# A change to a kernel

A Trainium2 kernel in raw Bass. Each change is traced through the code before it is run; then its result is given, and at the end why.

## The inputs

The reference program's inputs, by name, type and shape:

~~~text
x: float32 [3125, 128]
src: int32 [103125]
dst: int32 [103125]
edge_attr_16: float32 [103125, 16]
edge_weight: float32 [103125]
L0_gnn_W_enc: float32 [128, 128]
L0_gnn_b_enc: float32 [128]
L0_gnn_bn_gamma: float32 [128]
L0_gnn_bn_beta: float32 [128]
L0_gnn_bn_mean: float32 [128]
L0_gnn_bn_var: float32 [128]
L0_gnn_W1: float32 [128, 128]
L0_gnn_b1: float32 [128]
L0_gnn_W2: float32 [128, 128]
L0_gnn_b2: float32 [128]
L1_gnn_W_neigh: float32 [128, 128]
L1_gnn_W_self: float32 [128, 128]
L1_gnn_b_self: float32 [128]
L2_gnn_weights: float32 [5, 128, 128]
L2_gnn_biases: float32 [5, 128]
L2_gnn_edge_ws: float32 [5, 128, 16]
L2_gnn_edge_bs: float32 [5, 128]
L3_gnn_W: float32 [128, 128]
L3_gnn_edge_w: float32 [16, 128]
L3_gnn_b: float32 [128]
~~~

## The kernel

This version passes the check below. Parts that the changes do not touch are left out, as marked.

~~~python
from contextlib import ExitStack
import concourse.bass as bass
from concourse import mybir
import numpy as np
F32 = mybir.dt.float32
BF16 = mybir.dt.bfloat16
FP8 = mybir.dt.float8e4
I32 = mybir.dt.int32
ALU = mybir.AluOpType
ACT = mybir.ActivationFunctionType
AX = mybir.AxisListType
P = 128
N = 3125
NT = -(-N // P)
NP = NT * P
NLAST = N - (NT - 1) * P
E = 103125
EC = E // P
ET = EC + 1
ELAST = E - P * EC
EK = 16
EPS = 1e-5
SLOTS = 64
ROWS = E // SLOTS + 2
PAIRS = (NT + 1) // 2
COLS = PAIRS * P
CB = 8
CA_COUNT = 1
CA_WEIGHT = 2
CG = 16
CLAST = -(-NLAST // (2 * CG)) * 2 * CG
NGRP = ((PAIRS - 1) * P + CLAST) // CG
NBAT = NGRP * CG // CB
U = 8
NU = -(-ET // U)
ELU = E - (NU - 1) * U * P
WIN = 76
UB = 15
USTEP = 31
WOFF = 22
CH = 4
CHUNKS = [(c, min(CH, NT - c)) for c in range(0, NT, CH)]
GROUPS = [slice(a, b) for a, b in ((0, 1), (1, 3), (3, 7), (7, 13), (13, 19), (19, NT))]
NSG = len(GROUPS)
PK = EK + 2
GT = 5
NG = NT // GT
DUMP = NP
LN_STAGES = (2, 3, 8)
NONE, WEIGHT, ATTR, PROD = range(4)
def quick_constants():
    c = np.zeros((P, 4 * P), np.float32)
    c[:, 0:P] = np.eye(P)
    c[:, P:2 * P] = 1.0
    c[:, 2 * P:3 * P] = np.arange(P)[None, :]
    c[:, 3 * P:4 * P] = np.triu(np.ones((P, P)), 1)
    base = np.zeros((1, NU * U), np.float32)
    base[0] = np.repeat(USTEP * np.arange(NU) - WOFF, U)
    return {"c_quick": c, "c_base": base}
def dense_items():
    out = []
    for st, who in (("enc", "act"), ("gcn1", "act"), ("gcn2", "dve"), ("self", "dve")):
        out += [(st, c, w, who) for c, w in CHUNKS]
    out += [("neigh", 2 * q, min(2, NT - 2 * q), "dve") for q in range(PAIRS)]
    for l in range(5):
        out += [(f"edge{l}", c, w, "act" if l < 4 else "dve") for c, w in CHUNKS]
    out += [("last", c, w, "act") for c, w in CHUNKS]
    return out
def quick_program(nc, a, out, verdict, sems):
    with ExitStack() as ctx:
        def sb(name, shape, dt=F32):
            return ctx.enter_context(nc.sbuf_tensor("quick_" + name, shape, dt))
        def sem(name):
            return sems.enter_context(nc.semaphore("quick_" + name))
        const = sb("const", [P, 4 * P])
        ident, ones, iota, below = (const[:, i * P:(i + 1) * P] for i in range(4))
        A8 = sb("A8", [P, NT, NP], FP8)
        X = sb("X", [P, NT, P])
        T = sb("T", [P, NT, P])
        T3 = sb("T3", [P, NT, 3, P], BF16)
        PTc = sb("PTc", [P, 2, CH * P])
        W = sb("W", [P, 11, P])
        WEDGE = sb("WEDGE", [EK + 3, 5, P])
        big = sb("big", [P, 4 * NT * P])
        hot_low = sb("hot_low", [P, 2, CB * P], BF16)
        hot_high = sb("hot_high", [P, 2, 4, CB * NT], BF16)
        iota_b = sb("iota_b", [P, P], BF16)
        ident_b = sb("ident_b", [P, P], BF16)
        src_e = sb("src_e", [P, NU * U], I32)
        rel_e = sb("rel_e", [P, NU * U])
        dis_e = sb("dis_e", [P, NU * U])
        deg = sb("deg", [P, 10, NT])
        offs = sb("offs", [P, 8, NT])
        row_i = sb("row_i", [P, 3, NT], I32)
        stats = sb("stats", [P, NT, 6])
        mv = sb("mv", [P, NT, 2])
        sd = sb("sd", [P, 2, NT])
        flags = sb("flags", [P, 8 + NT])
        idx = sb("idx", [P, 3, U], I32)
        got = sb("got", [P, 3, U])
        zero_b = sb("zero_b", [1, 512], BF16)
        ones_b = sb("ones_b", [P, 1], BF16)
        root = sb("root", [P, 2, NT])
        DEG_IN, DEG_OUT1, DIS, DIS2, INV, DISSQ, DIS2SQ, SQ, SQ2, IN1 = range(10)
        work = A8[:, :, :].rearrange("p j n -> p (j n)")[:, 0:16 * NT * P].bitcast(F32)
        RAW = work[:, 0:2 * NT * P].bitcast(I32).rearrange("p (j s) -> p j s", j=NT)
        RAW_W = work[:, 0:2 * NT * P].rearrange("p (j s) -> p j s", j=NT)[:, :, 2 * SLOTS:4 * SLOTS]
        M1 = work[:, 2 * NT * P:3 * NT * P].rearrange("p (j s) -> p j s", j=NT)
        M2 = work[:, 3 * NT * P:4 * NT * P].rearrange("p (j s) -> p j s", j=NT)
        hist_hot = big[:, 0:3 * U * WIN // 2].bitcast(BF16).rearrange("p (b t w) -> p b t w", b=3, t=U)
        WRAW = big[:, 3800:4056].rearrange("p (b f) -> p b f", b=2)
        EWR = big[:, 4056:4136].rearrange("p (l k) -> p l k", l=5)
        rows = big[:, 4500:4500 + 4 * P].rearrange("p (r f) -> p r f", r=4)
        dst_p = big[:, 5050:5050 + ET].bitcast(I32)
        dst_n = big[:, 5860:5860 + ET].bitcast(I32)
        not_less = big[:, 6670:6670 + ET]
        count_row = big[0:1, 7500:7500 + NP]
        pos_i = big[0:NU, 1000:1000 + 2 * U * P].bitcast(I32).rearrange("p (a c) -> p a c", a=2)
        pos_f = T[0:NU, 0:2 * U, :].rearrange("p (a g) c -> p a (g c)", a=2)
        base = dis_e
        flat = T3[:, :, :, :].rearrange("p a b c -> p (a b c)")[:, 0:5 * 2 * PAIRS * SLOTS].rearrange(
            "p (k j s) -> p k j s", k=5, j=2 * PAIRS)
        wlists = T3[:, :, :, :].rearrange("p a b c -> p (a b c)")[:, 0:5 * COLS].rearrange("p (k m) -> p k m", k=5)
        t3_rest = T3[:, :, :, :].rearrange("p a b c -> p (a b c)")[:, 5 * COLS:]
        n_low = CA_WEIGHT * COLS // CB
        minus_low = t3_rest[:, 0:2 * n_low].bitcast(F32)
        squares = t3_rest[:, 2 * n_low:2 * n_low + CA_WEIGHT * P]
        lists = big[:, 0:5 * COLS // 2].bitcast(BF16).rearrange("p (k m) -> p k m", k=5)
        zero_i = big[0:3, 4200:4200 + 4 * SLOTS].bitcast(I32)
        bias = big[0:1, 11800:11800 + 4 * P].rearrange("p (r f) -> p r f", r=4)
        root_bn = big[:, 11284:11284 + 2 * P].rearrange("p (r f) -> p r f", r=2)
        bn = big[:, 10900:10900 + 3 * P].rearrange("p (r f) -> p r f", r=3)
        sq_row = big[0:1, 4500:4500 + NP]
        scratch = big[:, 7700:7700 + NP].bitcast(BF16).rearrange("p (b n) -> p b n", b=2)
        AW = big[:, :].rearrange("p (b j c) -> p b j c", b=4, j=NT)
        AUG = big[0:EK + 3, 0:NP]
        ea_u = big[:, NP:NP + 3 * P].rearrange("p (b t k) -> p b t k", b=3, t=U)
        eas = big[:, NP + 400:NP + 400 + 3 * 136].rearrange("p (b t k) -> p b t k", b=3, t=U)
        hot_d = big[:, NP + 900:NP + 900 + 3 * U * WIN].rearrange("p (b t w) -> p b t w", b=3, t=U)
        G = big[:, 2 * NP:2 * NP + 3 * U * P].rearrange("p (b t f) -> p b t f", b=3, t=U)
        EWB = big[:, 3 * NP:3 * NP + U * P].rearrange("p (t f) -> p t f", t=U)
        ea_t = big[:, 3 * NP + U * P:3 * NP + (U + 3) * P].rearrange("p (b c) -> p b c", b=3)
        b3_row = big[:, 3 * NP + 1500:3 * NP + 1500 + P]
        sum_t = T[:, :, :].rearrange("p j f -> p (j f)")
        ps = ctx.enter_context(nc.psum_tensor("quick_ps", [P, 8, 512], F32))
        psb = ps[:, :, :].rearrange("p b c -> p (b c)").bitcast(BF16).rearrange("p (b c) -> p b c", b=8)
        rows_d = nc.dram_tensor("quick_rows", [ROWS, 4 * SLOTS], I32).ap()
        dis_d = nc.dram_tensor("quick_dis", [NP, 1], F32).ap()
        roots_d = nc.dram_tensor("quick_roots", [3, NP], F32).ap()
        table_d = nc.dram_tensor("quick_table", [NP, P], F32).ap()
        wlist_d = nc.dram_tensor("quick_wlist", [P, 5, COLS], BF16).ap()
        loaded = sem("loaded")
        filled = sem("filled")
        pads_in = sem("pads_in")
        table_in = sem("table_in")
        pos_in = sem("pos_in")
        dst_in = sem("dst_in")
        pos_ready = sem("pos_ready")
        pos_turned = sem("pos_turned")
        turned_taken = sem("turned_taken")
        hist_ready = sem("hist_ready")
        hist_used = sem("hist_used")
        row_counted = sem("row_counted")
        ptr_ready = sem("ptr_ready")
        ptr_go = sem("ptr_go")
        w_turned = sem("w_turned")
        root_asked = sem("root_asked")
        root_done = sem("root_done")
        dve_done = sem("dve_done")
        rows_ready = sem("rows_ready")
        lists_in = sem("lists_in")
        flat_ready = sem("flat_ready")
        turn_ready = sem("turn_ready")
        turn_taken = sem("turn_taken")
        wl_out = sem("wl_out")
        wl_in = sem("wl_in")
        lows_ready = sem("lows_ready")
        squared = sem("squared")
        low_ready = sem("low_ready")
        high_ready = sem("high_ready")
        hot_ready = sem("hot_ready")
        hot_used = sem("hot_used")
        grp_free = sem("grp_free")
        adj_ready = sem("adj_ready")
# ... lines 185 to 190 left out
        dis_out = sem("dis_out")
        row_in = sem("row_in")
        p_ready = sem("p_ready")
        pt_ready = sem("pt_ready")
# ... lines 195 to 202 left out
        ea_taken = sem("ea_taken")
        dis_e_ready = sem("dis_e_ready")
        eas_ready = sem("eas_ready")
        unit_used = sem("unit_used")
# ... lines 207 to 226 left out
        ea_in = [sem(f"ea_in{r}") for r in range(3)]
        dis_got = [sem(f"dis_got{r}") for r in range(3)]
        rows_got = [sem(f"rows_got{r}") for r in range(3)]
        items = dense_items()
        NI = len(items)
# ... lines 232 to 236 left out
        def z_taken(k):
            who = items[k][3]
            return {"act": z_free_act, "dve": z_free_dve}[who], sum(i[3] == who for i in items[:k + 1])
        def before(k):
            return max((i for i in range(k) if place[i] % 2 == place[k] % 2), default=None)
        STAGES = list(first_item)
        SPLITS = ["gcn1", "gcn2", "edge0", "edge1", "edge2", "edge3", "edge4"]
        SOURCE = {"gcn1": "enc", "gcn2": "gcn1", "edge0": "neigh", "edge1": "edge0", "edge2": "edge1",
                  "edge3": "edge2", "edge4": "edge3"}
        def p_bank(k):
            return ps[:, place[k] % 2, :]
        def z_bank(k):
            return ps[:, 2 + place[k] % 2, :]
        def tiles_done_act(st):
            return sum(item_count[s] for s in STAGES[:STAGES.index(st) + 1] if items[first_item[s]][3] == "act")
        LOADED = [0]
        block = ctx.enter_context(nc.Block())
        @block.sync
        def _(sp):
            def load(dst, src, arrived=loaded):
                LOADED[0] += arrived is loaded
                return sp.dma_start(dst, src).then_inc(arrived, 16)
# ... lines 259 to 269 left out
            load(X[0:NLAST, NT - 1, :], a["x"][(NT - 1) * P:N, :])
            for i, n in enumerate(("L0_gnn_W_enc", "L0_gnn_W1", "L0_gnn_W2")):
                load(W[:, i, :], a[n])
            load(W[:, 4:9, :], a["L2_gnn_weights"].rearrange("l a b -> a l b"))
            load(W[:, 9, :], a["L3_gnn_W"])
            load(WRAW[:, 0, :], a["L1_gnn_W_neigh"])
            load(WRAW[:, 1, :], a["L1_gnn_W_self"])
            load(EWR[:, :, :], a["L2_gnn_edge_ws"].rearrange("l d e -> d l e"))
            load(WEDGE[EK:EK + 1, :, :], a["L2_gnn_edge_bs"].rearrange("(o l) d -> o l d", o=1))
            load(WEDGE[EK + 1:EK + 2, :, :], a["L2_gnn_biases"].rearrange("(o l) d -> o l d", o=1))
            load(WEDGE[EK + 2:EK + 3, :, :], a["L2_gnn_edge_bs"].rearrange("(o l) d -> o l d", o=1))
            for i, n in enumerate(("L0_gnn_b_enc", "L0_gnn_b1", "L0_gnn_b2", "L1_gnn_b_self")):
                load(bias[:, i, :], a[n].rearrange("(o d) -> o d", o=1))
            for i, n in enumerate(("L0_gnn_bn_gamma", "L0_gnn_bn_beta", "L0_gnn_bn_mean", "L0_gnn_bn_var")):
                load(rows[:, i, :], a[n].rearrange("(o d) -> o d", o=1).broadcast_to([P, P]))
            n_full = E // SLOTS
            rest = E - n_full * SLOTS
            src_d = a["src"]
            w_d = a["edge_weight"].bitcast(I32)
            load(rows_d[n_full - 1:ROWS, :], zero_i[:, :], pads_in)
            sp.wait_ge(pads_in, 16)
            for col, d in ((0, src_d), (2 * SLOTS, w_d)):
                load(rows_d[0:n_full, col:col + SLOTS], d[0:n_full * SLOTS].rearrange("(r s) -> r s", s=SLOTS), table_in)
                load(rows_d[0:n_full - 1, col + SLOTS:col + 2 * SLOTS],
                     d[SLOTS:n_full * SLOTS].rearrange("(r s) -> r s", s=SLOTS), table_in)
                tail = d[n_full * SLOTS:E].rearrange("(o s) -> o s", o=1)
                load(rows_d[n_full:n_full + 1, col:col + rest], tail, table_in)
                load(rows_d[n_full - 1:n_full, col + SLOTS:col + SLOTS + rest], tail, table_in)
            sp.wait_ge(sq_out, 1)
            sp.dma_start(roots_d[0:1, :].rearrange("o (j p) -> p (o j)", p=P), deg[:, SQ, :],
                         allow_slow_non_contiguous=True).then_inc(sq_in, 16)
            sp.wait_ge(sq_in, 16)
            sp.wait_ge(turn_taken, 10)
            sp.dma_start(sq_row, roots_d[0:1, :]).then_inc(sq_in, 16)
            sp.dma_start(wlist_d[:, :, :], lists[:, :, :]).then_inc(wl_out, 16)
            sp.wait_ge(dis_out, 1)
            sp.dma_start(dis_d.rearrange("(j p) o -> p (j o)", p=P), deg[:, DIS2, :],
                         allow_slow_non_contiguous=True).then_inc(row_in, 16)
            sp.dma_start(roots_d[1:2, :].rearrange("o (j p) -> p (o j)", p=P), deg[:, SQ2, :],
                         allow_slow_non_contiguous=True).then_inc(row_in, 16)
            sp.dma_start(roots_d[2:3, :].rearrange("o (j p) -> p (o j)", p=P), deg[:, DIS2, :],
                         allow_slow_non_contiguous=True).then_inc(row_in, 16)
            sp.wait_ge(p_ready, first_item["gcn2"] + item_count["gcn2"])
            sp.wait_ge(wl_out, 16)
            sp.dma_start(wlists[:, :, :], wlist_d[:, :, :]).then_inc(wl_in, 16)
            sp.wait_ge(p_ready, first_item["neigh"] + item_count["neigh"])
            sp.wait_ge(row_in, 48)
            sp.dma_start(AUG[EK + 1:EK + 3, :], roots_d[1:3, :]).then_inc(aug_rows, 16)
            sp.dma_start(b3_row, a["L3_gnn_b"].rearrange("(o d) -> o d", o=1).broadcast_to([P, P])).then_inc(aug_rows, 16)
            ea_d = a["edge_attr_16"]
            def unit(u, r, taken):
                sp.wait_ge(ea_taken, taken)
                sp.dma_start(ea_u[:, r, :, :], ea_d[bass.ds(u * (U * P), U * P), :].rearrange(
                    "(p t) k -> p t k", p=P)).then_inc(ea_in[r], 16)
            def all_units(base):
                with sp.Fori(0, NU // 3) as i:
                    for r in range(3):
                        unit(i * 3 + r, r, i * 3 + (r + 1 + base))
                unit(NU - 2, 0, NU - 2 + 1 + base)
                sp.wait_ge(ea_taken, NU + base)
                first, full = (NU - 1) * U * P, ELU // U
                sp.dma_start(ea_u[0:full, 1, :, :], ea_d[first:first + full * U, :].rearrange(
                    "(p t) k -> p t k", t=U)).then_inc(ea_in[1], 16)
                sp.dma_start(ea_u[full:full + 1, 1, 0:ELU - full * U, :], ea_d[first + full * U:E, :].rearrange(
                    "(p t) k -> p t k", p=1)).then_inc(ea_in[1], 16)
            all_units(0)
            sp.wait_ge(ewb_zero, 1)
            for t in range(U):
                sp.dma_start(EWB[t * EK:(t + 1) * EK, t, :], a["L3_gnn_edge_w"]).then_inc(ewb_zero, 16)
            for k in range(first_item["last"], NI):
                c, w = items[k][1:3]
                sp.wait_ge(*z_taken(k))
                sp.dma_start(table_d[c * P:(c + w) * P, :].rearrange("(j p) f -> p j f", p=P),
                             T[:, c:c + w, :]).then_inc(xw_out, 16)
# ... lines 344 to 349 left out
            sp.wait_ge(stored, 32)
        def wide(ap, n):
            return ap.unsqueeze(2).broadcast_to([ap.shape[0], ap.shape[1], n])
        def windows():
            step, over = USTEP * UB, WIN - USTEP
            copies, adds = [], []
            for b in range(-(-NU // UB)):
                lo = over if b else WOFF
                hi = min(step + over, NP - (step * b - WOFF))
                copies.append((b, lo, hi, step * b - WOFF + lo))
                if b:
                    adds.append((b, 0, over, step * b - WOFF))
            return copies, adds
        @block.gpsimd
        def _(pool):
            turns = [0]
            def fetch(k, r, u, out_of, table, arrived):
                pool.tensor_copy(idx[:, r, :], src_e[:, bass.ds(u * U, U)]).then_inc(pool_turn, 1)
                pool.wait_ge(pool_turn, k)
                gather(r, out_of, table, arrived)
            def gather(r, out_of, table, arrived):
                pool.sem_inc(scr, 1)
                for t in range(U):
                    pool.indirect_dma_start(out=out_of(r, t), out_offset=None, in_=table[:, :],
                                            in_offset=bass.IndirectOffsetOnAxis(ap=idx[:, r, t:t + 1], axis=0)
                                            ).then_inc(arrived[r], 16)
            pool.wait_ge(rows_ready, 1)
            pool.wait_ge(table_in, 8 * 16)
            for j in range(NT):
                pool.indirect_dma_start(out=RAW[:, j, :], out_offset=None, in_=rows_d[:, :],
                                        in_offset=bass.IndirectOffsetOnAxis(ap=row_i[:, 1, j:j + 1], axis=0)
                                        ).then_inc(lists_in, 16)
            pool.wait_ge(row_in, 48)
            pool.wait_ge(turned_taken, 1)
            def keep(r, u, n):
                pool.wait_ge(dis_got[r], n)
                pool.tensor_copy(dis_e[:, bass.ds(u * U, U)], got[:, r, :]).then_inc(dis_e_ready, 1)
            fetch(1, 0, 0, lambda r, t: got[:, r, t:t + 1], dis_d, dis_got)
            with pool.Fori(0, NU // 3) as i:
                for d in (1, 2, 3):
                    u = i * 3 + d
                    fetch(i * 3 + (d + 1), d % 3, u, lambda r, t: got[:, r, t:t + 1], dis_d, dis_got)
                    keep((d - 1) % 3, i * 3 + (d - 1), i * (16 * U) + 16 * U)
            fetch(NU, (NU - 1) % 3, NU - 1, lambda r, t: got[:, r, t:t + 1], dis_d, dis_got)
            keep((NU - 2) % 3, NU - 2, 16 * U * ((NU - 2) // 3 + 1))
            keep((NU - 1) % 3, NU - 1, 16 * U * ((NU - 1) // 3 + 1))
            pool.wait_ge(xw_out, 16 * item_count["last"])
            def rows_of(r, k):
                pool.wait_ge(gathered_used, k)
                pool.wait_ge(idx_ready, k)
                gather(r, lambda r, t: G[:, r, t, :], table_d, rows_got)
            with pool.Fori(0, NU // 3) as i:
                for r in range(3):
                    rows_of(r, i * 3 + (r + 1))
            rows_of(0, NU - 1)
            rows_of(1, NU)
        @block.vector
        def _(v):
            n = [0]
            def link(ins, wait=True):
                n[0] += 1
                ins.then_inc(dve_done, 1)
                if wait:
                    v.wait_ge(dve_done, n[0])
            tt, ts = v.tensor_tensor, v.tensor_scalar
            link(v.memset(dst_p[:, EC:ET], NP), False)
            link(v.memset(dst_n[:, EC:ET], NP), False)
            link(v.memset(pos_i[96:NU, 0, :], 0), False)
            link(v.memset(pos_i[96:NU, 1, :], -1000), False)
            link(v.memset(ones_b[:, :], 1.0), False)
            link(v.memset(zero_i[:, :], 0), False)
            link(v.memset(zero_b[:, :], 0.0), False)
            link(v.memset(deg[:, :, :], 1.0), False)
            link(v.memset(X[:, NT - 1, :], 0.0))
            v.sem_inc(filled, 1)
            v.sem_inc(ea_taken, 3)
            v.wait_ge(pos_in, 6 * 16)
            link(v.tensor_copy(pos_f[:, 1, :], pos_i[:, 1, :]))
            v.sem_inc(pos_ready, 1)
            link(v.tensor_copy(pos_f[:, 0, :], pos_i[:, 0, :]))
            v.sem_inc(pos_ready, 1)
            v.wait_ge(pos_turned, 1)
            def units_of(ap, half):
                return ap.rearrange("p (u t) -> p t u", t=U)[:, 4 * half:4 * half + 4, :]
            def turned(a_i, half):
                return ps[:, 4 + 2 * a_i + half, :].rearrange("p (t u) -> p t u", t=4)[:, :, 0:NU]
# ... lines 436 to 441 left out
            def window_of(to, u):
                return tt(to, iota[:, 0:WIN].unsqueeze(1).broadcast_to([P, U, WIN]),
                          wide(rel_e[:, bass.ds(u * U, U)], WIN), ALU.is_equal)
            def hist_unit(u, r, k):
                v.wait_ge(hist_used, k)
                window_of(hist_hot[:, r, :, :], u).then_inc(hist_ready, 1)
# ... lines 448 to 511 left out
            link(tt(T[:, :, :], T[:, :, :], bn[:, 2:3, :].broadcast_to([P, NT, P]), ALU.add))
            link(tt(T[:, :, :], T[:, :, :], wide(deg[:, DIS, :], P), ALU.mult))
            v.sem_inc(x_ready, 1)
            spread = iota.unsqueeze(1).broadcast_to([P, NT, P])
            link(tt(M1, spread, wide(offs[:, 4, :], P), ALU.is_ge), False)
            link(tt(M2, spread, wide(offs[:, 5, :], P), ALU.is_lt))
            link(tt(M1, M1, M2, ALU.mult))
            v.wait_ge(lists_in, NT * 16)
# ... lines 520 to 537 left out
            def low_hot(b, m, lists, n_c):
                return tt(hot_low[:, b, 0:n_c * P].rearrange("p (c l) -> p c l", c=n_c),
                          iota_b[:, :].unsqueeze(1).broadcast_to([P, n_c, P]),
                          wide(lists[:, 0, bass.ds(m, n_c)], P), ALU.is_equal)
            def high_hot(b, m, lists=lists):
                return tt(hot_high[:, b, 0, :].rearrange("p (c j) -> p c j", c=CB),
                          iota_b[:, 0:NT].unsqueeze(1).broadcast_to([P, CB, NT]),
                          wide(lists[:, 1, bass.ds(m, CB)], NT), ALU.is_equal)
            A8_words = A8[:, :, :].rearrange("p j n -> p (j n)").bitcast(I32).rearrange("p (j n) -> p j n", j=NT)
            link(v.memset(A8_words[:, :, ((NT - 1) * P + CLAST) // 4:], 0))
# ... lines 548 to 562 left out
            def split(st):
                base = SPLITS.index(st) * NSG
                def rest(g):
                    v.wait_ge(hi_ready, base + g + 1)
                    sl = GROUPS[g]
                    tt(T[:, sl, :], T[:, sl, :], T3[:, sl, 0, :], ALU.subtract).then_inc(r_ready, 1)
                def last(g):
                    v.wait_ge(mid_ready, base + g + 1)
                    sl = GROUPS[g]
                    tt(T3[:, sl, 2, :], T[:, sl, :], T3[:, sl, 1, :], ALU.subtract).then_inc(t3_ready, 1)
                for g in range(NSG):
                    rest(g)
                    if g:
                        last(g - 1)
                last(NSG - 1)
            def take(st, scale, tiles=None):
                for k in range(first_item[st], first_item[st] + item_count[st]):
                    if tiles is not None and k != tiles:
                        continue
                    c, w = items[k][1:3]
                    v.wait_ge(z_ready, k + 1)
                    for i in range(w):
                        ins = v.scalar_tensor_tensor(out=X[:, c + i, :], in0=z_bank(k)[:, i * P:(i + 1) * P],
                                                     scalar=deg[:, scale, c + i:c + i + 1], in1=X[:, c + i, :],
                                                     op0=ALU.mult, op1=ALU.add)
                    ins.then_inc(z_free_dve, 1)
                    v.wait_ge(*z_taken(k))
                    stats_of(c, w)
            def stats_of(c, w):
                for i in range(w):
                    ins = v.bn_stats(stats[:, c + i, :], X[:, c + i, :])
                link(ins)
                for i in range(w):
                    ins = v.bn_aggr(mv[:, c + i, :], stats[:, c + i, :])
                link(ins, False)
            roots = [2]
            def norm(out_t):
                v.wait_ge(dve_done, n[0])
                link(ts(root[:, 0, 0:NT], mv[:, :, 1], EPS, None, ALU.add))
                v.sem_inc(root_asked, 1)
                roots[0] += 1
                v.wait_ge(root_done, roots[0])
                link(v.reciprocal(sd[:, 0, :], root[:, 1, 0:NT]))
                for j in range(NT):
                    ins = ts(out_t[:, j, :], X[:, j, :], mv[:, j, 0:1], sd[:, 0, j:j + 1], ALU.subtract, ALU.mult)
                link(ins)
            link(v.reciprocal(deg[:, DIS2SQ, :], deg[:, DEG_OUT1, :]), False)
            v.wait_ge(root_done, 2)
            link(v.tensor_copy(deg[:, SQ2, :], root[:, 1, 0:NT]), False)
            link(v.reciprocal(deg[:, DIS2, :], root[:, 1, 0:NT]))
            v.sem_inc(dis_out, 1)
            split("gcn1")
            for j in range(NT):
                v.wait_ge(sums_in, j + 1)
                v.tensor_reduce(flags[:, 8 + j:9 + j], scratch[:, j % 2, 0:N], AX.X, ALU.max).then_inc(max_free, 1)
            v.wait_ge(max_free, NT)
            split("gcn2")
            take("gcn2", DIS)
            norm(T)
            v.sem_inc(x_ready, 1)
            for k in range(first_item["self"], first_item["self"] + item_count["self"]):
                c, w = items[k][1:3]
                v.wait_ge(z_ready, k + 1)
                tt(X[:, c:c + w, :], z_bank(k)[:, 0:w * P].rearrange("p (t f) -> p t f", t=w), T[:, c:c + w, :],
                   ALU.add).then_inc(z_free_dve, 1)
            v.wait_ge(wl_in, 16)
            done0 = NBAT
            for q in range(PAIRS):
                with v.Fori(0, (CLAST if q == PAIRS - 1 else P) // CB // 2) as i:
                    for b in range(2):
                        at = i * 2 + (b + q * (P // CB))
                        m = (i * 2 + b) * CB + q * P
                        v.wait_ge(hot_used, i * 2 + (b + q * (P // CB) + done0 + 1))
                        high_hot(b, m, wlists).then_inc(high_ready, 1)
                        low_hot(b, m, wlists, CB - CA_WEIGHT)
                        v.wait_ge(high_ready, i * 2 + (b + q * (P // CB) + 1))
                        tt(hot_high[:, b, 1:4, :].rearrange("p k (c j) -> p k c j", c=CB),
                           hot_high[:, b, 0:1, :].rearrange("p k (c j) -> p k c j", c=CB).broadcast_to([P, 3, CB, NT]),
                           wlists[:, 2:5, bass.ds(m, CB)].unsqueeze(3).broadcast_to([P, 3, CB, NT]),
                           ALU.mult).then_inc(hot_ready, 1)
                if q > 1:
                    take("neigh", INV, first_item["neigh"] + q - 2)
            for q in (PAIRS - 2, PAIRS - 1):
                take("neigh", INV, first_item["neigh"] + q)
            norm(X)
            link(tt(T[:, :, :], X[:, :, :], wide(deg[:, DIS2, :], P), ALU.mult))
            v.sem_inc(x_ready, 1)
            v.wait_ge(aug_rows, 32)
            link(v.memset(EWB[:, :, :], 0.0))
            v.sem_inc(ewb_zero, 1)
            def windows_of_unit(u, r):
                return window_of(hot_d[:, r, :, :], u)
            def attr_unit(u, r, k, got_n):
                v.wait_ge(ea_in[r], got_n)
                v.wait_ge(dis_e_ready, k)
                v.wait_ge(unit_used, k)
                tt(eas[:, r, :, 0:EK], ea_u[:, r, :, :], wide(dis_e[:, bass.ds(u * U, U)], EK), ALU.mult).then_inc(ea_taken, 1)
                v.tensor_copy(eas[:, r, :, EK], dis_e[:, bass.ds(u * U, U)])
                windows_of_unit(u, r).then_inc(eas_ready, 1)
            with v.Fori(0, NU // 3) as i:
# ... lines 663 to 674 left out
            for l in range(5):
                split(f"edge{l}")
            take("edge4", DIS2)
            norm(X)
            v.sem_inc(x_ready, 1)
# ... lines 680 to 689 left out
            v.sem_inc(msg_ready, 1)
            v.wait_ge(dis_e_ready, NU)
            for r in range(3):
                v.tensor_copy(idx[:, r, :], src_e[:, r * U:(r + 1) * U]).then_inc(idx_ready, 1)
            def product_unit(u, r, k, k2, got_n, more=True):
                v.wait_ge(gathered_used, k)
                windows_of_unit(u, r).then_inc(hotd_ready, 1)
                v.wait_ge(rows_got[r], got_n)
                if more:
                    v.tensor_copy(idx[:, r, :], src_e[:, bass.ds((u + 3) * U, U)]).then_inc(idx_ready, 1)
                for h in range(2):
                    v.wait_ge(e_ready, k2 + h)
                    sl = G[:, r, 4 * h:4 * h + 4, :]
                    tt(sl, sl, ps[:, 7, :].rearrange("p (t f) -> p t f", t=4), ALU.mult).then_inc(msg_ready, 1)
                    if h == 0:
                        v.sem_inc(ea_taken, 1)
# ... lines 706 to 725 left out
        def _(act):
            def root_of():
                roots[0] += 1
                act.wait_ge(root_asked, roots[0])
                if roots[0] == 1:
                    act.activation(root_bn[:, 1, :], root_bn[:, 0, :], ACT.Sqrt)
                act.activation(root[:, 1, :], root[:, 0, :], ACT.Sqrt).then_inc(root_done, 1)
            def move(k):
                act.wait_ge(p_ready, k + 1)
                if before(k) is not None:
                    act.wait_ge(z_ready, before(k) + 1)
                w = items[k][2] * P
                act.copy(PTc[:, place[k] % 2, 0:w], p_bank(k)[:, 0:w]).then_inc(pt_ready, 1)
# ... lines 739 to 751 left out
            def stage(st, extra=None):
                ks = range(first_item[st], first_item[st] + item_count[st])
                for k in ks:
                    move(k)
                    if items[k][3] == "act" and k > ks[0]:
                        take(k - 1)
                    if extra:
                        extra(k - ks[0])
                if items[ks[-1]][3] == "act":
                    take(ks[-1])
            def split(st):
                base = SPLITS.index(st) * NSG
                src_st = SOURCE[st]
                if src_st == "enc":
                    act.wait_ge(x_ready, 1)
                    act.wait_ge(turn_taken, 10)
                elif src_st == "neigh":
                    act.wait_ge(x_ready, 3)
                else:
                    act.wait_ge(*z_taken(first_item[src_st] + item_count[src_st] - 1))
                for g in range(NSG):
                    sl = GROUPS[g]
                    act.copy(T3[:, sl, 0, :], T[:, sl, :]).then_inc(hi_ready, 1)
                    if g:
                        mid(base, g - 1)
                mid(base, NSG - 1)
            def mid(base, g):
                sl = GROUPS[g]
                act.wait_ge(r_ready, base + g + 1)
                act.copy(T3[:, sl, 1, :], T[:, sl, :]).then_inc(mid_ready, 1)
# ... lines 782 to 791 left out
            def from_group(g, out_a, out_b, **narrow):
                for h, to in enumerate((out_a, out_b)):
                    if to is not None:
                        ins = act.activation(to, ps[:, 4 + 2 * g + h, 0:CG * NT].rearrange("p (c j) -> p j c", c=CG),
                                             ACT.Copy, **narrow)
                ins.then_inc(grp_free, 1)
            def minus_lows(lists, ca):
                theirs = lists[:, 0, :].rearrange("p (m c) -> p m c", c=CB)[:, :, CB - ca:CB]
                lows[0] += 1
                act.activation(minus_low[:, 0:ca * COLS // CB].rearrange("p (m c) -> p m c", c=ca), theirs, ACT.Copy,
                               scale=-1.0).then_inc(lows_ready, 1)
                act.wait_ge(lows_ready, lows[0])
            def low_hots(k, b, m, ca):
                act.wait_ge(hot_used, k + 1)
                act.wait_ge(low_ready, k + 1)
                for c in range(ca):
                    ins = act.activation(squares[:, c * P:(c + 1) * P], iota_b[:, :], ACT.Square,
                                         bias=minus_low[:, bass.ds(m * ca + c, 1)])
                ins.then_inc(squared, 1)
                act.wait_ge(squared, k + 1)
                act.activation(hot_low[:, b, (CB - ca) * P:], squares[:, 0:ca * P], ACT.Relu, bias=ones[:, 0:1],
                               scale=-1.0).then_inc(low_ready, 1)
# ... lines 814 to 821 left out
                second = None if q == PAIRS - 1 else A8[:, :, col + P:col + P + CG]
                for b in range(2 if m + 1 < NGRP else 0):
                    low_hots(2 * m + 2 + b, b, 2 * m + 2 + b, CA_COUNT)
                act.wait_ge(hot_used, 2 * m + 2 + 2)
                from_group(g, A8[:, :, col:col + CG], second, saturate=False)
            root_of()
            split("gcn1")
            def row_copies(i):
                for j in range(4 * i, min(4 * i + 4, NT)):
                    act.wait_ge(adj_ready, NT)
                    if j >= 2:
                        act.wait_ge(max_free, j - 1)
                    act.copy(scratch[:, j % 2, 0:N], A8[:, j, 0:N]).then_inc(sums_in, 1)
            stage("gcn1", row_copies)
            split("gcn2")
            stage("gcn2")
            root_of()
            stage("self")
            act.wait_ge(wl_in, 16)
            k0 = first_item["neigh"]
            act.wait_ge(z_ready, k0)
            def sums_out(q, par, w):
                act.wait_ge(p_ready, q + (k0 + 1))
                act.wait_ge(z_ready, q + (k0 - 1))
                act.copy(PTc[:, par, 0:w * P], p_bank(k0 + par)[:, 0:w * P]).then_inc(pt_ready, 1)
            def pair_out(q, par, follow, last=False):
                n_g = CLAST // CG if last else P // CG
                for g in range(n_g):
                    if follow and g == n_g - 1:
                        sums_out(q - 1, 1 - par, 2)
                    if not (last and g == n_g - 1):
                        for b in range(2):
                            m = q * (P // CB) + (2 * g + 2 + b)
                            low_hots(m + NBAT, b, m, CA_WEIGHT)
                    act.wait_ge(hot_used, q * (P // CB) + (2 * g + 2 + 2 + NBAT))
                    from_group(g % 2, AW[:, 2 * par, :, g * CG:(g + 1) * CG], AW[:, 2 * par + 1, :, g * CG:(g + 1) * CG])
            minus_lows(wlists, CA_WEIGHT)
            low_hots(NBAT, 0, 0, CA_WEIGHT)
            low_hots(NBAT + 1, 1, 1, CA_WEIGHT)
            pair_out(0, 0, False)
            with act.Fori(0, (PAIRS - 1) // 2 - 1) as i:
                pair_out(i * 2 + 1, 1, True)
                pair_out(i * 2 + 2, 0, True)
            pair_out(PAIRS - 2, 1, True)
            pair_out(PAIRS - 1, 0, True, last=True)
            sums_out(PAIRS - 1, 0, NT - 2 * (PAIRS - 1))
            root_of()
            for l in range(5):
                split(f"edge{l}")
                stage(f"edge{l}")
            root_of()
            stage("last")
            def turn_unit(r, k):
                act.wait_ge(et_ready, k)
                act.copy(ea_t[:, r, :], ps[:, 7, 0:P]).then_inc(et_in, 1)
            with act.Fori(0, NU // 3) as i:
                for r in range(3):
                    turn_unit(r, i * 3 + (r + 1))
            turn_unit(0, NU - 1)
            turn_unit(1, NU)
            root_of()
        @block.tensor
        def _(pe):
            mm = pe.matmul
            pe.sem_inc(hist_used, 3)
            pe.sem_inc(hot_used, 2)
            pe.sem_inc(unit_used, 3)
            pe.sem_inc(gathered_used, 3)
            def zero_bank(b):
                return mm(ps[:, b, :], zero_b[0:1, 0:P], zero_b[0:1, :], start=True, stop=False, skip_group_check=True)
            def by_bank(unit):
                for b in range(-(-NU // UB)):
                    m = min(UB, NU - b * UB)
                    with pe.Fori(0, m // 3) as i:
                        for r in range(3):
                            unit(b, i * (3 * USTEP) + r * USTEP, r, i * 3 + (b * UB + r), i)
                    for r in range(m % 3):
                        unit(b, (m // 3 * 3 + r) * USTEP, r, b * UB + m // 3 * 3 + r, None)
# ... lines 900 to 909 left out
            def hist_unit(b, col, r, u, _):
                pe.wait_ge(hist_ready, u + 1)
                for t in range(U):
                    ins = mm(ps[0:1, b, bass.ds(col, WIN)], ones_b[:, :], hist_hot[:, r, t, :],
                             start=False, stop=False, skip_group_check=True)
                ins.then_inc(hist_used, 1)
# ... lines 916 to 952 left out
            def buffers_free(k):
                if before(k) is not None:
                    pe.wait_ge(pt_ready, before(k) + 1)
            def turn(k, src):
                _, c, w, _ = items[k]
                buffers_free(k)
                for i in range(w):
                    ins = pe.transpose(p_bank(k)[:, i * P:(i + 1) * P], src[:, c + i, :], ident)
                ins.then_inc(p_ready, 1)
            def spread(k):
                st, c, w, _ = items[k]
                buffers_free(k)
                for j in range(NT):
                    if place[k] == 0:
                        for g, tiles in enumerate(GROUPS):
                            if tiles.start == j:
                                pe.wait_ge(t3_ready, SPLITS.index(st) * NSG + g + 1)
                    for part in range(3):
                        ins = mm(p_bank(k)[:, 0:w * P], T3[:, j, part, :], A8[:, j, c * P:(c + w) * P],
                                 start=(j == 0 and part == 0), stop=(j == NT - 1 and part == 2))
                ins.then_inc(p_ready, 1)
            def stage(st, fill):
                ks = range(first_item[st], first_item[st] + item_count[st])
                for k in ks:
                    fill(k)
                    if k > ks[0]:
                        product(k - 1)
                product(ks[-1])
            stage("enc", lambda k: turn(k, X))
            for m in range(10):
                k, half = m // 2, m % 2
# ... lines 984 to 1021 left out
            pe.wait_ge(x_ready, 2)
            stage("self", lambda k: turn(k, T))
            k0 = first_item["neigh"]
            def neigh(par, w, js):
                for j in js:
                    for i in range(w):
                        ins = mm(p_bank(k0 + par)[:, i * P:(i + 1) * P], T[:, j, :], AW[:, 2 * par + i, j, :],
                                 start=False, stop=False, skip_group_check=True)
                return ins
            def neigh_start(q, par, last=False):
                pe.wait_ge(grp_free, 2 * NGRP + 2 if last else q * (P // CG) + (NGRP + P // CG + 2))
                pe.wait_ge(pt_ready, q + (k0 - 1))
                zero_bank(par)
            def neigh_product(q, par, w):
                pe.wait_ge(pt_ready, q + (k0 + 1))
                pe.wait_ge(z_free_dve, q + (z_taken(k0 - 1)[1] - 1))
                for i in range(w):
                    ins = mm(z_bank(k0 + par)[:, i * P:(i + 1) * P], PTc[:, par, i * P:(i + 1) * P], W[:, 3, :],
                             start=True, stop=True)
                ins.then_inc(z_ready, 1)
# ... lines 1042 to 1071 left out
            def attr_unit(b, col, r, u, _):
                pe.wait_ge(eas_ready, u + 1)
                for t in range(U):
                    ins = mm(ps[0:EK + 1, b, bass.ds(col, WIN)], eas[:, r, t, :], hot_d[:, r, t, :],
                             start=False, stop=False, skip_group_check=True)
                ins.then_inc(unit_used, 1)
# ... lines 1078 to 1081 left out
            pe.wait_ge(x_ready, 4)
            stage("last", lambda k: turn(k, X))
            pe.wait_ge(flag_go, 1)
            mm(ps[0:1, 4, 0:1], sd[:, 1, 0:1], ones[:, 0:1], start=True, stop=True).then_inc(flag_mm, 1)
# ... lines 1086 to 1091 left out
            def product_unit(b, col, r, u, i):
# ... lines 1093 to 1106 left out
                for t in range(U):
                    if t == 4:
                        pe.wait_ge(msg_ready, u * 2 + 3)
                    ins = mm(ps[:, b, bass.ds(col, WIN)], G[:, r, t, :], hot_d[:, r, t, :],
                             start=False, stop=False, skip_group_check=True)
                ins.then_inc(gathered_used, 1)
# ... lines 1113 to 1118 left out
def steps():
    out = [("turn", "X", "PT"), ("dense", 0)]
    for st, kind, scale, loop in ((1, NONE, "dis", True), (2, NONE, "dis", True)):
        out += [("sum", kind, scale, loop), ("turn", "AG", "PT"), ("dense", st)]
    out += [("turn", "X", "XT"), ("sum", WEIGHT, "inv", False), ("turn", "AG", "PT")]
    out += [("sum", ATTR, "dis2", False), ("turn", "AG", "AUG"), ("dense", 3)]
    for st in range(4, 9):
        out += [("sum", NONE, "dis2", True), ("turn", "AG", "PT"), ("dense", st)]
    out += [("turn", "X", "PT"), ("dense", 9), ("sum", PROD, None, False), ("final",)]
    return out
# ... lines 1129 to 1141 left out
def general_program(nc, a, out, verdict, sems):
    with ExitStack() as ctx:
        def sb(name, shape, dt=F32):
            return ctx.enter_context(nc.sbuf_tensor(name, shape, dt))
        def sem(name):
            return sems.enter_context(nc.semaphore(name))
# ... lines 1148 to 1151 left out
        X = sb("X", [P, NT, P])
        T = sb("T", [P, NT, P])
        AG = sb("AG", [P, NT, P])
        Y = sb("Y", [P, NT, P])
        PT = sb("PT", [P, NP])
        XT = sb("XT", [P, NP])
        AUG = sb("AUG", [P, NP])
        W = sb("W", [P, 11, P])
        WRAW = sb("WRAW", [P, 2, P])
        EWR = sb("EWR", [P, 5, EK])
        WEDGE = sb("WEDGE", [EK + 1, 5, P])
# ... lines 1163 to 1173 left out
        deg = sb("deg", [P, 6, NT])
# ... lines 1175 to 1181 left out
        before = sb("before", [P, P])
# ... lines 1183 to 1195 left out
        z = ctx.enter_context(nc.psum_tensor("z", [P, 2, 2 * 512], F32))
        ps_hist = ctx.enter_context(nc.psum_tensor("ps_hist", [P, 512], F32))
        ps_row = ctx.enter_context(nc.psum_tensor("ps_row", [P, 512], F32))
        ps_mul = ctx.enter_context(nc.psum_tensor("ps_mul", [P, 512], F32))
        ps_sum = ctx.enter_context(nc.psum_tensor("ps_sum", [P, 512], F32))
        table = nc.dram_tensor("table", [NP, P], F32).ap()
        sums = nc.dram_tensor("sums", [NP + P, P], F32).ap()
# ... lines 1203 to 1244 left out
        def free_count(k):
            return sum(f == fills[k] for f in fills[:k + 1])
        z_free = {"act": z_free_act, "dve": z_free_dve}
        def tile(k, i):
            return z[:, k % 2, i * P:(i + 1) * P]
        def region(k):
            return z[:, k % 2, 0:GT * P]
# ... lines 1252 to 1261 left out
        N_LOADS = []
        def wanted(engine):
            return engine.value_load(verdict[0:1, 0:1], min_val=0, max_val=1)
        @block.sync
        def _(sp):
            with sp.If(wanted(sp) == 1):
                def load(dst, src, s=loaded):
                    sp.dma_start(dst, src).then_inc(s, 16)
                    if s is loaded:
                        N_LOADS.append(1)
# ... lines 1272 to 1297 left out
                for s in order:
                    if s[0] == "sum":
# ... lines 1300 to 1306 left out
                        if k:
                            sp.wait_ge(ag_ready, k)
                            sp.wait_ge(z_free_act, ag_turned[k - 1])
                        sp.dma_start(AG[:, :, :], sums[0:NP, :].rearrange("(j p) f -> p j f", p=P)).then_inc(summed, 16)
                        k += 1
                sp.wait_ge(x_ready, 4)
# ... lines 1313 to 1318 left out
        def _(pool):
            with pool.If(wanted(pool) == 1):
                pool.sem_inc(tile_through, 1)
                k = 0
                for s in order:
                    if s[0] != "sum":
                        continue
                    with pool.Fori(0, ET) as t:
# ... lines 1327 to 1329 left out
                        pool.indirect_dma_start(
                            out=gathered[:, :], out_offset=None, in_=table[:, :],
                            in_offset=bass.IndirectOffsetOnAxis(ap=src_col[:, 0:1], axis=0)).then_inc(gather_done[k], 16)
                        pool.wait_ge(joined_ready, t + (k * ET + 1))
                        pool.sem_inc(pool_turn, 1)
                        pool.wait_ge(zeroed, 16 * (k + 1))
                        pool.indirect_dma_start(
                            out=sums[:, :], out_offset=bass.IndirectOffsetOnAxis(ap=row_col[:, 0:1], axis=0),
                            in_=joined[:, :], in_offset=None, compute_op=ALU.add).then_inc(scatter_done[k], 16)
                        pool.wait_ge(scatter_done[k], t * 16 + 16)
# ... lines 1340 to 1342 left out
        TD = 12
        @block.vector
        def _(v):
            with v.If(wanted(v) == 1):
                n = [0]
                def link(ins, wait=True):
                    n[0] += 1
                    ins.then_inc(dve_done, 1)
                    if wait:
                        v.wait_ge(dve_done, n[0])
# ... lines 1353 to 1363 left out
                def histogram(which, slot, base):
# ... lines 1365 to 1368 left out
                    with v.Fori(0, ET // 2) as t2:
                        for b in range(2):
                            t = t2 * 2 + b
                            v.wait_ge(hot_used, t + (base + 1))
                            v.tensor_tensor(hot_low[:, b, :], iota_b[:, :],
                                            low[:, bass.ds(t, 1)].broadcast_to([P, P]), ALU.is_equal)
                            v.tensor_tensor(hot_high[:, b, 0:NT], iota_b[:, 0:NT],
                                            high[:, bass.ds(t, 1)].broadcast_to([P, NT]), ALU.is_equal).then_inc(hot_ready, 1)
                    v.wait_ge(hot_used, base + ET + 2)
                    link(v.tensor_copy(deg[:, slot, :], ps_hist[:, 0:NT]))
# ... lines 1379 to 1400 left out
                def scale_of(name):
                    return {"dis": 2, "dis2": 3, "inv": 4}[name]
                def each_node(kind):
                    return deg[:, scale_of(kind), :].unsqueeze(2).broadcast_to([P, NT, P])
                def norm(k0, out):
                    for g in range(NG):
                        v.wait_ge(z_ready, k0 + g + 1)
                        sl = slice(g * GT, (g + 1) * GT)
                        link(v.tensor_tensor(Y[:, sl, :], region(k0 + g).rearrange("p (t f) -> p t f", t=GT),
                                             X[:, sl, :], ALU.add))
                        v.sem_inc(z_free_dve, 1)
                    norm_rows(out)
# ... lines 1413 to 1434 left out
                for s in order:
# ... lines 1436 to 1456 left out
                    elif s[0] == "sum":
# ... lines 1458 to 1465 left out
                        with v.Fori(0, ET) as t:
                            def done(i):
                                v.wait_ge(dve_done, t * TD + (base + i))
                            v.wait_ge(tile_through, t + (first + 1))
                            v.tensor_copy(src_col[:, :], src_i[:, bass.ds(t, 1)]).then_inc(dve_done, 1)
                            v.tensor_copy(row_f[:, :], dst_f[:, bass.ds(t, 1)]).then_inc(dve_done, 1)
                            v.tensor_copy(pay_col[:, 0:EK], attr[:, bass.ds(t, 1), :].rearrange("p o k -> p (o k)")).then_inc(dve_done, 1)
                            v.tensor_copy(pay_col[:, EK:EK + 1], weight[:, bass.ds(t, 1)]).then_inc(dve_done, 1)
                            done(4)
                            v.tensor_scalar(diag[:, :], ident, row_f[:, 0:1], None, ALU.mult).then_inc(dve_done, 1)
# ... lines 1476 to 1622 left out
def build(nc, a, out):
    with ExitStack() as sems:
        verdict = sems.enter_context(nc.sbuf_tensor("verdict", [1, 1], I32))
        quick_program(nc, a, out, verdict, sems)
        general_program(nc, a, out, verdict, sems)
def host_arrays():
    c_general, c_sel = general_constants()
    return {"c_general": c_general, "c_sel": c_sel, **quick_constants()}
_OUT = "out_0_dram"
def kernel(**inputs):
    import concourse.bacc as bacc
    from concourse.bass_utils import run_bass_kernel_spmd
    nc = bacc.Bacc("TRN2", target_bir_lowering=False, num_devices=1)
    arrays, args = {}, {}
    for name, a in {**inputs, **host_arrays()}.items():
        a = np.ascontiguousarray(a)
        arrays[f"in_{name}_dram"] = a
        args[name] = nc.dram_tensor(f"in_{name}_dram", a.shape, mybir.dt.from_np(a.dtype), kind="ExternalInput").ap()
    out = nc.dram_tensor(_OUT, (N, P), F32, kind="ExternalOutput").ap()
    build(nc, args, out)
    return run_bass_kernel_spmd(nc, [arrays], core_ids=[0]).results[0][_OUT]
~~~

## The check

Each version is built for the chip and then run in the instruction-level simulator with its race detector on. The run must end, and the outputs must be finite and agree with the reference within bounds. A version can fail by a data race, a semaphore race, a deadlock, NaN or inf, wrong values, a read of memory that it has not written, or a refusal by the build. The simulator fills memory that was never written with NaN and refuses most reads of bytes that still belong to an earlier tile.

## Change 1, to the kernel above

~~~diff
--- before.py
+++ after.py
@@ -46,6 +46,7 @@
 GT = 5
 NG = NT // GT
 DUMP = NP
+DW = 16
 LN_STAGES = (2, 3, 8)
 NONE, WEIGHT, ATTR, PROD = range(4)
 def quick_constants():
@@ -97,7 +98,6 @@
         sd = sb("sd", [P, 2, NT])
         flags = sb("flags", [P, 8 + NT])
         idx = sb("idx", [P, 3, U], I32)
-        got = sb("got", [P, 3, U])
         zero_b = sb("zero_b", [1, 512], BF16)
         ones_b = sb("ones_b", [P, 1], BF16)
         root = sb("root", [P, 2, NT])
@@ -126,6 +126,8 @@
         minus_low = t3_rest[:, 0:2 * n_low].bitcast(F32)
         squares = t3_rest[:, 2 * n_low:2 * n_low + CA_WEIGHT * P]
         lists = big[:, 0:5 * COLS // 2].bitcast(BF16).rearrange("p (k m) -> p k m", k=5)
+        got = big[:, 0:3 * U * DW].rearrange("p (r t w) -> p r t w", r=3, t=U)
+        dis_w = big[:, 400:400 + NT * DW].rearrange("p (j w) -> p j w", j=NT)
         zero_i = big[0:3, 4200:4200 + 4 * SLOTS].bitcast(I32)
         bias = big[0:1, 11800:11800 + 4 * P].rearrange("p (r f) -> p r f", r=4)
         root_bn = big[:, 11284:11284 + 2 * P].rearrange("p (r f) -> p r f", r=2)
@@ -145,7 +147,7 @@
         ps = ctx.enter_context(nc.psum_tensor("quick_ps", [P, 8, 512], F32))
         psb = ps[:, :, :].rearrange("p b c -> p (b c)").bitcast(BF16).rearrange("p (b c) -> p b c", b=8)
         rows_d = nc.dram_tensor("quick_rows", [ROWS, 4 * SLOTS], I32).ap()
-        dis_d = nc.dram_tensor("quick_dis", [NP, 1], F32).ap()
+        dis_d = nc.dram_tensor("quick_dis", [NP, DW], F32).ap()
         roots_d = nc.dram_tensor("quick_roots", [3, NP], F32).ap()
         table_d = nc.dram_tensor("quick_table", [NP, P], F32).ap()
         wlist_d = nc.dram_tensor("quick_wlist", [P, 5, COLS], BF16).ap()
@@ -303,8 +305,7 @@
             sp.dma_start(sq_row, roots_d[0:1, :]).then_inc(sq_in, 16)
             sp.dma_start(wlist_d[:, :, :], lists[:, :, :]).then_inc(wl_out, 16)
             sp.wait_ge(dis_out, 1)
-            sp.dma_start(dis_d.rearrange("(j p) o -> p (j o)", p=P), deg[:, DIS2, :],
-                         allow_slow_non_contiguous=True).then_inc(row_in, 16)
+            sp.dma_start(dis_d.rearrange("(j p) o -> p j o", p=P), dis_w[:, :, :]).then_inc(row_in, 16)
             sp.dma_start(roots_d[1:2, :].rearrange("o (j p) -> p (o j)", p=P), deg[:, SQ2, :],
                          allow_slow_non_contiguous=True).then_inc(row_in, 16)
             sp.dma_start(roots_d[2:3, :].rearrange("o (j p) -> p (o j)", p=P), deg[:, DIS2, :],
@@ -383,14 +384,14 @@
             pool.wait_ge(turned_taken, 1)
             def keep(r, u, n):
                 pool.wait_ge(dis_got[r], n)
-                pool.tensor_copy(dis_e[:, bass.ds(u * U, U)], got[:, r, :]).then_inc(dis_e_ready, 1)
-            fetch(1, 0, 0, lambda r, t: got[:, r, t:t + 1], dis_d, dis_got)
+                pool.tensor_copy(dis_e[:, bass.ds(u * U, U)], got[:, r, :, 0]).then_inc(dis_e_ready, 1)
+            fetch(1, 0, 0, lambda r, t: got[:, r, t, :], dis_d, dis_got)
             with pool.Fori(0, NU // 3) as i:
                 for d in (1, 2, 3):
                     u = i * 3 + d
-                    fetch(i * 3 + (d + 1), d % 3, u, lambda r, t: got[:, r, t:t + 1], dis_d, dis_got)
+                    fetch(i * 3 + (d + 1), d % 3, u, lambda r, t: got[:, r, t, :], dis_d, dis_got)
                     keep((d - 1) % 3, i * 3 + (d - 1), i * (16 * U) + 16 * U)
-            fetch(NU, (NU - 1) % 3, NU - 1, lambda r, t: got[:, r, t:t + 1], dis_d, dis_got)
+            fetch(NU, (NU - 1) % 3, NU - 1, lambda r, t: got[:, r, t, :], dis_d, dis_got)
             keep((NU - 2) % 3, NU - 2, 16 * U * ((NU - 2) // 3 + 1))
             keep((NU - 1) % 3, NU - 1, 16 * U * ((NU - 1) // 3 + 1))
             pool.wait_ge(xw_out, 16 * item_count["last"])
@@ -610,6 +611,8 @@
             v.wait_ge(root_done, 2)
             link(v.tensor_copy(deg[:, SQ2, :], root[:, 1, 0:NT]), False)
             link(v.reciprocal(deg[:, DIS2, :], root[:, 1, 0:NT]))
+            v.wait_ge(wl_out, 16)
+            link(v.tensor_copy(dis_w[:, :, :], wide(deg[:, DIS2, :], DW)))
             v.sem_inc(dis_out, 1)
             split("gcn1")
             for j in range(NT):
@@ -855,6 +858,7 @@
                             low_hots(m + NBAT, b, m, CA_WEIGHT)
                     act.wait_ge(hot_used, q * (P // CB) + (2 * g + 2 + 2 + NBAT))
                     from_group(g % 2, AW[:, 2 * par, :, g * CG:(g + 1) * CG], AW[:, 2 * par + 1, :, g * CG:(g + 1) * CG])
+            act.wait_ge(dis_e_ready, NU)
             minus_lows(wlists, CA_WEIGHT)
             low_hots(NBAT, 0, 0, CA_WEIGHT)
             low_hots(NBAT + 1, 1, 1, CA_WEIGHT)
~~~

### Trace

1. The diff, hunk by hunk.
   - `DW = 16`: a new width constant.
   - `got` loses its own tensor `[P, 3, U]`.
   - `got` becomes `big[:, 0:384]` viewed `[P, 3, 8, 16]`. `dis_w` is new at `big[:, 400:800]`, viewed `[P, 25, 16]`.
   - `dis_d` grows from `[NP, 1]` to `[NP, 16]`.
   - SP stores `dis_w` instead of `deg[:, DIS2, :]`, still with 16 on `row_in`.
   - Pool gathers 16-wide rows into `got[:, r, t, :]`, and `keep` reads `got[:, r, :, 0]`.
   - DVE gains a wait on `wl_out` and a broadcast copy into `dis_w` before `dis_out`.
   - ACT gains `act.wait_ge(dis_e_ready, NU)` before `minus_lows(wlists, ...)`.

2. Sizes. N = 3125 gives NT = 25, NP = 3200, PAIRS = 13, COLS = 1664. E = 103125 gives EC = 805, ET = 806, NU = 101. `got` needs 3·8·16 = 384 words and `dis_w` needs 25·16 = 400, so words 0–383 and 400–799 are disjoint and inside the 12800 of `big`. SBUF shrinks by 96 bytes per partition.

3. Who else owns words 0–799 of `big`? `hist_hot` (0–911) is early. `lists` covers 5·1664/2 = 4160 words. `AW[:, 0]` covers 0–3199. `AUG` covers 0–3199 on 19 partitions. The others lie higher: `zero_i` 4200, `sq_row` 4500–7699, `scratch` 7700–10899, `bn` 10900, `root_bn` 11284, `bias` 11800. The questions are therefore `lists` before, and `AW` and `AUG` after.

4. Is `lists` dead when `dis_w` is written? Its readers are the SP store `sp.dma_start(wlist_d[:, :, :], lists[:, :, :]).then_inc(wl_out, 16)`, the DVE hot builders of the adjacency phase, and ACT's `minus_lows(lists, ...)`. The store has a single increment of 16, and the new `v.wait_ge(wl_out, 16)` takes the full count, which the Trainium skill's DMA page says is what shows the data moved. The later neighbour phase uses `wlists` in T3, not `lists`. The store is covered.

5. Do the engine reads of `lists` finish first? ACT waits `lows_ready` right after its read in `minus_lows`. The second `root_of()` on ACT comes after the adjacency groups, each of which waits `hot_used`. DVE passes `v.wait_ge(root_done, 2)` before the new copy. It is the second because DVE sets `roots = [2]` and its next ask, in `norm` after gcn2, matches the ACT call following `stage("gcn2")`. `hot_used` comes from PE after `hot_ready`, so the DVE hot reads are behind it too. The writers of `lists` are ordered through `turn_taken` 10, which SP waits before the store. Some adjacency lines are left out, but this chain rests on printed ones.

6. Can the new DVE wait hang? SP needs `sq_out`, then `sq_in` 16, then `turn_taken` 10, and then issues the store; none of these follows `dis_out`. The `sq_out` increment is in left-out lines, but SP already had to pass it for the `sq_row` load. `turn_taken` 10 concerns filling `lists`, which the adjacency phase, finished by `root_done` 2, already consumes. SP's next wait, `dis_out`, comes after issuing the store. No cycle appears.

7. The copy itself: `link(v.reciprocal(deg[:, DIS2, :], ...))` waits for its own completion, so the next instruction reads finished values even though the skill's VectorE page says a DRAIN alone does not protect such a read. `wide(deg[:, DIS2, :], 16)` is `[128, 25, 16]`, equal to `dis_w`. The copy is linked with a wait, then `sem_inc(dis_out, 1)`. `n[0]` counts one increment more on both sides, so later `dve_done` values stay consistent.

8. The store: `dis_d.rearrange("(j p) o -> p j o", p=P)` is `[128, 25, 16]` with a contiguous 16-element last dim, so no slow-access flag is needed. The SBUF side takes partitions from dim 0 alone. Every one of 3200 rows gets all 16 words, so no gather can reach unwritten DRAM. `row_in` still totals 3·16 = 48, matching the waits in Pool and SP.

9. The gathers: `table[:, :]` is now `[3200, 16]`, indexed on axis 0, and the output is `[128, 16]`, the form that `G[:, r, t, :]` has with the 128-wide table. Element 0 of each row is DIS2 of the node, so `got[:, r, :, 0]` is `[128, 8]` with step 16, equal in shape to the `dis_e` slice. SBUF to SBUF on Pool is legal. Values equal the old ones.

10. Is the first gather ordered after `lists` and `dis_w`? Pool waits `row_in` 48; SP issues those three DMAs after `dis_out`, which follows `wl_out`. Words 0–383 are therefore free of `lists` readers through the same chain.

11. Slot reuse in `got`. Trip i = 0: fetch unit 1 to slot 1, keep 0; fetch 2 to slot 2, keep 1; fetch 3 to slot 0, keep 2. Unit 3 overwrites slot 0, whose `keep` was issued two fetches earlier; the idx copies of later fetches are queued behind it and awaited through `pool_turn`, and GPSIMD is FIFO per Q7. In trip 16, unit 49 goes to slot 1 after unit 46 was kept in trip 15. Trip 32 ends by fetching 99 and keeping 98. Then 100 goes to slot 1 (97 was kept), and 99 and 100 are kept. `dis_got` thresholds: each unit adds 8·16 = 128 and slot counts i·128 + 128 match.

12. Does `AW` overwrite a live `got`? The first `AW` write is ACT's `from_group` in `pair_out(0, 0, False)`, behind `act.wait_ge(dis_e_ready, NU)`. Keeps number 99 + 2 = 101 = NU, each one increment on completion, so every `got` read is done. Every gather was awaited by a keep. The `dis_w` store was awaited by Pool's `row_in` 48, so it is ordered before ACT transitively. `AUG` rows come later, after `p_ready` of neigh.

13. Does that ACT wait create a cycle? Pool up to the last keep needs `rows_ready`, `table_in`, `row_in`, `turned_taken` and its own DMAs, all produced before the neighbour phase. `xw_out` is waited only after the keeps. DVE may stall in its neighbour loop on `hot_used`, and PE with it, but neither feeds Pool there. The wait costs time only.

14. Does anything between `dis_out` and the neighbour phase touch words 0–799? The printed gcn1, gcn2 and self lines use T, T3, X, A8, PTc, `scratch` and PSUM, with `scratch` at 7700 and up. The left-out `take` and `product` bodies show nothing either way; no printed view there lies in this range apart from those listed in step 3.

15. Weighing: shapes, counts and overlaps all close. The riskiest new access is the `got`/`dis_w` alias under `AW`, closed by `act.wait_ge(dis_e_ready, NU)`; its counterpart against `lists` is closed by `v.wait_ge(wl_out, 16)`. No fault was found, so the forecast is a pass, with left-out lines as the remaining doubt.

Verdict before the run: it passes the check (chance of passing: 90 in 100).

### Result

The version passed the check. It also gave the right result on a Trainium2 chip.

## Why change 1 passed

A near version failed with a data race:

~~~text
RaceCondition: Single-core race (core 0)
WRITE(quick_big) without proper synchronization with prior op READ(quick_big) that updates quick_wl_out to 16, but this WRITE only waited on quick_wl_out >= 0. The prior op is SDMA packets on HWDGE queue of SP (qSPDynamicHW) engines 0,1,2,3,4,5,6,7,8,9,10,11,12,13,14,15 (#42 on engine 0).
Prior Instruction I-99 :  SP DMACopy out=[dt.bfloat16@quick_wlist_set:[[8320, 128], [1, 8320]]] in=[dt.bfloat16@quick_big_set:[[25600, 128], [1, 8320]]] queue=qSPDynamicHW mode=Copy oob_is_err=True cce_op=AluOpType.bypass single_packet=False ant_dge_precooked=True  update:S[quick_wl_out]+=16
[cut]
~~~

From that version to this one:

~~~diff
--- before.py
+++ after.py
@@ -612,4 +612,5 @@
             link(v.tensor_copy(deg[:, SQ2, :], root[:, 1, 0:NT]), False)
             link(v.reciprocal(deg[:, DIS2, :], root[:, 1, 0:NT]))
+            v.wait_ge(wl_out, 16)
             link(v.tensor_copy(dis_w[:, :, :], wide(deg[:, DIS2, :], DW)))
             v.sem_inc(dis_out, 1)
~~~

The riskiest spot is the alias of `dis_w` (words 400–799 of `big`) on `lists` (words 0–4159, 5·1664/2). SP reads `lists` by `sp.dma_start(wlist_d[:, :, :], lists[:, :, :]).then_inc(wl_out, 16)`. DVE reaches the new copy through `v.wait_ge(root_done, 2)`, which covers the adjacency engines but not that DMA. `v.wait_ge(wl_out, 16)` covers it: the Trainium skill's DMA page states that only the full 16 means all the data has landed.

The near version differs only by that line. Its message names the prior op as the SP copy whose input is `quick_big_set` and whose output is `quick_wlist_set`, and says the write had waited only on `quick_wl_out >= 0`. The writing instruction is cut from the message; the copy into `dis_w` is the likely one, since the added wait stands just before it.

Pool's gathers into `got` (words 0–383) inherit the order: `dis_out` follows the copy, SP issues the `dis_d` store after it, and Pool waits for `row_in` 48. At the other end, `act.wait_ge(dis_e_ready, NU)` holds `AW` back until all 101 keeps are done. A version without that second wait was not run. The chip run gave the right result.

The trace in hindsight. The forecast was right. Step 4 decided it: it found the `wlist_d` store as the reader of `lists` that needs ordering and closed it with the full count of 16. Step 6 showed that the wait makes no cycle, and step 12 closed the far end at 99 + 2 = 101 keeps. One claim is false: step 5 says that its chain rests on printed lines, but the PE adjacency lines that raise `hot_used` and the DVE calls of the hot builders there are left out. Steps 5 and 14 thus lean partly on left-out adjacency, `take` and `product` lines, which only step 14 grants; the simulator pass settles for the checker that nothing there conflicts.

To carry over. When a buffer is moved onto memory that a DMA still reads, check that the first new writer is ordered after that DMA, for example by a wait for its full completion count, by the writer itself or through an engine that has waited for it, since engine semaphores that cover only the other readers do not cover the DMA. Check also that the next owner of the bytes waits for the new buffer's last reader.
